# A change to a kernel

A Trainium2 kernel in raw Bass. Each change is traced through the code before it is run; then its result is given, and at the end why.

## The kernel

This version passes the check below. Parts that the changes do not touch are left out, as marked.

~~~python
from contextlib import ExitStack
import numpy as np
import concourse.bass as bass
from concourse import mybir
ALU = mybir.AluOpType
ACT = mybir.ActivationFunctionType
AX = mybir.AxisListType
F32 = mybir.dt.float32
BF16 = mybir.dt.bfloat16
I32 = mybir.dt.int32
F16 = mybir.dt.float16
U8 = mybir.dt.uint8
F8 = mybir.dt.float8e4
P = 128
D = 128
BANK = 512
EPS_LN = 1e-5
ROUND = 12582912.0
UNIT = 2.0 ** -9
LAYERS = 3
SAGE = ("W1l", "W1r", "W2l", "W2r", "W3l", "W3r")
GINE = ("We1", "We2", "Wu1", "Wu2")
class Shapes:
    def __init__(self, n_nodes, n_edges):
        self.N, self.E = n_nodes, n_edges
        self.NP = 125
        self.NB = n_nodes // self.NP
        self.EP = 125
        self.TG = 5
        self.NG = n_edges // (self.EP * self.TG)
        self.NT = self.NG * self.TG
        assert self.NP * self.NB == n_nodes and self.NT * self.EP == n_edges and self.NG % 2 == 1
        self.CH = -(-n_nodes // BANK)
        self.NBC = 4
        self.NC = -(-self.NB // self.NBC)
# ... lines 36 to 46 left out
        self.DT = 2
# ... lines 48 to 51 left out
        self.NX = 27
# ... lines 53 to 55 left out
    def cols(self, c):
        return c * self.NBC * self.NP, self.node_end[c]
    def pieces(self, g):
        lo, hi = self.window[g]
        return [(c, max(lo, self.cols(c)[0]), min(hi, self.node_end[c])) for c in range(self.NC)
                if max(lo, self.cols(c)[0]) < min(hi, self.node_end[c])]
    def blocks(self, c):
        return range(c * self.NBC, min(self.NB, (c + 1) * self.NBC))
class Plan:
    LEAD = 5
    PARTS = 3
    RATE = 2.3
    AFTER = 9
# ... lines 69 to 82 stand in the diff
            l, q = n // s.NC, n % s.NC
            if l == 0:
                counted = min(s.build_group[q] + 10, e)
                self.put("count", counted, q)
# ... lines 87 to 90 left out
            self.put("mix", o, n)
            if l + 1 < LAYERS:
# ... lines 93 to 107 stand in the diff
    def put(self, name, slot, i):
        self.at.setdefault((name, slot), []).append(i)
    def due(self, name, slot):
        return self.at.get((name, slot), [])
    def dve(self, slot):
        return min(slot + self.LEAD, max(slot, self.GB))
    def turn(self, slot, k):
        self.put("turn", slot, k)
        self.put("high", slot, k)
        self.put("rest", self.dve(slot), k)
    def dense(self, s):
        ends, slot, budget = [], 0, 0.0
# ... lines 120 to 133 left out
RING = 10
SB_RING = 5
PS_RING = 2
def carve(base, offset, dims, dt):
    size = {F32: 4, I32: 4, F16: 2, BF16: 2, U8: 1}[dt]
    n = size
    for d in dims:
        n *= d
    v = base[:, offset:offset + n]
    if dt != U8:
        v = v.bitcast(dt)
    if len(dims) == 2:
        v = v.rearrange("p (a b) -> p a b", b=dims[1])
# ... lines 147 to 153 stand in the diff
    U, KEPT = 5, 3
# ... lines 155 to 160 stand in the diff
    END = G + STORE + 1
    with ExitStack() as ctx:
        k = {}
        def sb(name, shape, dt=F32):
            k[name] = ctx.enter_context(nc.sbuf_tensor("f_" + name, shape, dt))
            return k[name]
        ps = ctx.enter_context(nc.psum_tensor("f_ps", [P, 8 * BANK], F32))
        ident, mean, cent = sb("ident", [P, P]), sb("mean", [P, P]), sb("cent", [P, P])
        weights = {n: sb(n, [P, D]) for n in SAGE + GINE}
        col = {n: sb(n, [P, 1]) for n in ("b1", "b2", "b3", "bu1", "bu2", "eps1", "epsln")}
        be1, unit = sb("be1", [P, D]), sb("unit", [P, 1])
        be2, be2rest, be2parts = sb("be2", [P, D]), sb("be2rest", [P, D]), sb("be2parts", [P, 3, D], BF16)
        ones = sb("ones", [P, P], BF16)
        src_idx = sb("src_idx", [P, NT], I32)
        first, last = sb("first", [1, NT], I32), sb("last", [1, NT], I32)
        key, low = sb("key", [P, NT]), sb("low", [P, NT])
        dst_abs = sb("dst_abs", [P, NT])
        next_key = sb("next_key", [P, NT], F16)
        iota = sb("iota", [P, CHUNK], F16)
        xT, hT, rcntT = sb("xT", [P, N]), sb("hT", [P, N]), sb("rcntT", [P, N])
        parts = sb("parts", [P, 2 * 3, NB, D], BF16)
        work = sb("work", [P, 2, CHUNK])
        rest = sb("rest", [P, 2, s.NBC * D])
        c25 = sb("c25", [P, N], U8)
        flag = sb("flag", [P, 4])
        adj = sb("adj", [P, NB, -(-(N + s.DW) // 4) * 4], U8)
        flat = adj[:, :, :].rearrange("p b n -> p (b n)")
        region = sb("region", [P, 19968], U8)[:, :]
        keys, o = carve(region, 0, (U, KEYS), F16)
        lows, o = carve(region, o, (U, s.DT, P), F16)
        nexts, o = carve(region, o, (s.DG, NB), F16)
        iota_i, _ = carve(region, 0, (CHUNK,), I32)
# ... lines 193 to 202 stand in the diff
        onehot, o = carve(flat, o, (OH, T, W), F32)
        aT, o = carve(flat, o, (2, CHUNK), F32)
        order, o = carve(flat, o, (2, NT), I32)
# ... lines 206 to 228 stand in the diff
        gathered = [sem(f"gathered{i}") for i in range(RW)]
        z_ready, pre_ready, msg_ready = sem("z_ready"), sem("pre_ready"), sem("msg_ready")
        oh_ready, agg_done, taken = sem("oh_ready"), sem("agg_done"), sem("taken")
        node_mixed, node_summed, up_mixed, up_active, down_mixed, node_added, stored = (
            sem("node_mixed"), sem("node_summed"), sem("up_mixed"), sem("up_active"), sem("down_mixed"),
# ... lines 234 to 236 left out
            return (g % KEPT) * BANK
# ... lines 238 to 247 stand in the diff
            lo, hi = s.cols(c)
            return hi - lo
# ... lines 250 to 257 stand in the diff
        def rest_rows(j):
            return rest[0:NP, j % 2, 0:len(s.blocks(j % NC)) * D]
        def t_rows(c):
            return ps[0:NP, T_PS:T_PS + len(s.blocks(c)) * D]
# ... lines 262 to 270 left out
        def node_ps(c, i):
            o = (2 * ((G - 2) % ZS) + i) * BANK if c == NC - 1 else (2 * ZS + AG + i) * BANK
            return ps[:, o:o + width(c)]
        def node_due(g, offset):
            return [c for c in range(NC) if s.node_group[c] + offset == g]
        block = ctx.enter_context(nc.Block())
# ... lines 277 to 286 stand in the diff
                sp.dma_start(col[n][:, :], t["L1_gnn_" + n].rearrange("(d a) -> d a", a=1)).then_inc(small_in, 16)
            sp.dma_start(col["eps1"][:, :], t["L1_gnn_eps"].partition_broadcast(P)).then_inc(small_in, 16)
            sp.dma_start(be1[:, :], t["L1_gnn_be1"].partition_broadcast(P)).then_inc(small_in, 16)
            sp.dma_start(be2[:, :], t["L1_gnn_be2"].partition_broadcast(P)).then_inc(small_in, 16)
# ... lines 291 to 293 left out
            sp.wait_ge(eye, 5)
            for q in range(NC):
                lo, hi = s.cols(q)
                sp.wait_ge(kept, s.build_group[q] + 1)
                sp.dma_start(counts[:, lo:hi].rearrange("(a b) n -> a b n", a=1),
# ... lines 299 to 304 stand in the diff
            for c in range(NC):
                b = s.blocks(c)
                sp.wait_ge(rows_kept, c + 1)
# ... lines 308 to 313 stand in the diff
                if EA <= g < G:
# ... lines 315 to 321 left out
        def _(pool):
# ... lines 323 to 332 left out
            pool.memset(lows[:, :, :, EVEN:P - 1], 0.0).then_inc(made, 1)
            pool.memset(lows[:, :, :, P - 1:P], 1.0).then_inc(made, 1)
            pool.wait_ge(eye, 2)
            pool.tensor_tensor(cent[:, :], ident[:, :], mean[:, :], ALU.subtract).then_inc(eye, 1)
            pool.memset(ones[:, :], 1.0).then_inc(eye, 1)
# ... lines 338 to 344 stand in the diff
            pool.wait_ge(rows_out[0], 16 * ((NC + 1) // 2))
# ... lines 346 to 355 left out
        def _(dve):
            n = [0]
            def step(ins):
# ... lines 359 to 379 stand in the diff
                slot, tt = g % U, g * s.DT
                if g == s.DG:
                    dve.tensor_scalar(keys[0:EP, slot, 0:s.DW * NB], iota[0:EP, 0:s.DW * NB], key[0:EP, tt:tt + 1],
# ... lines 383 to 392 left out
            def next_onehots(i):
                a, b = i * s.NX, min(s.DG, (i + 1) * s.NX)
                wide = [EP, b - a, NB]
                dve.tensor_tensor(
                    nexts[0:EP, a:b, :],
# ... lines 398 to 427 stand in the diff
                                  ALU.mult).then_inc(agg_kept, 1)
# ... lines 429 to 462 stand in the diff
            dve.tensor_scalar(be2[:, :], be2[:, :], 1.0 / UNIT, None, ALU.mult).then_inc(be2_ready, 1)
# ... lines 464 to 471 left out
            def window_onehots(g):
                lo, hi = s.window[g]
                if g >= OH:
                    dve.wait_ge(agg_done, g - OH + 1)
                for j in range(T):
# ... lines 477 to 486 stand in the diff
                                         op0=ALU.add, op1=ALU.add).then_inc(node_added, 1)
            def check_input():
                F, L = first[0:1, :], last[0:1, :]
# ... lines 490 to 529 left out
            def keep_flag():
# ... lines 531 to 537 stand in the diff
            window_onehots(1)
            check_input()
# ... lines 540 to 545 stand in the diff
                    node_add(c)
                if g < G:
# ... lines 548 to 553 left out
                    dve.tensor_tensor(pre[0:EP, g % PM, :], z_group(g), rows[0:EP, g % RW, :],
                                      ALU.add).then_inc(pre_ready, 1)
# ... lines 556 to 566 stand in the diff
                tt = g * s.DT
                base = act.value_load(first[0:1, tt:tt + 1], min_val=0, max_val=N - 1)
                act.wait_ge(summed, g + 1)
                if g:
                    act.wait_ge(kept, g)
# ... lines 572 to 591 stand in the diff
                    act.wait_ge(small_in, 16 * 9)
                act.wait_ge(mixed, i + 1)
                act.activation(at(hT, c), ps[:, O_PS:O_PS + width(c)], ACT.Relu,
                               bias=col[f"b{l + 1}"][:, 0:1]).then_inc(active, 1)
# ... lines 596 to 609 stand in the diff
                    if c >= 2:
                        act.wait_ge(node_mixed, c - 1)
                    act.copy(aT[:, c % 2, 0:width(c)], agg_ps(c, *s.cols(c))).then_inc(taken, 1)
# ... lines 613 to 621 left out
        def _(pe):
            pe.wait_ge(eye, 4)
            pe.wait_ge(made, 3)
            def sum_group(g):
# ... lines 626 to 632 left out
                if g:
                    pe.wait_ge(nexts_in, (g - 1) // s.NX + 1)
                    ins = pe.matmul(ps[:, o:o + NB], lows[0:EP, (g - 1) % U, 1, :], nexts[0:EP, g - 1, :], start=False,
                                    stop=False, skip_group_check=True)
                if g < s.DG:
# ... lines 638 to 681 stand in the diff
                    else:
                        pe.wait_ge(x2_ready, i - 2 * NC)
                o = ps[:, O_PS:O_PS + width(c)]
# ... lines 685 to 691 stand in the diff
                if c >= 2:
                    pe.wait_ge(rows_kept, c - 1)
                for i, b in enumerate(s.blocks(c)):
                    o = rows_ps(c) + i * D
                    ins = pe.matmul(ps[0:NP, o:o + D], hT[:, b * NP:(b + 1) * NP], weights["We1"][:, :], start=True,
                                    stop=True)
                ins.then_inc(rows_mixed, 1)
            def dense_unit(i, b, p):
                l, c = i // NC, i % NC
                lo, hi = s.cols(c)
# ... lines 702 to 710 stand in the diff
                ins = pe.matmul(ps[:, dense_ps(i):dense_ps(i) + width(c)], parts[0:NP, (l % 2) * 3 + p, b, :],
                                adj[0:NP, b, lo:hi].bitcast(F8), start=b == 0 and p == 0,
                                stop=b == NB - 1 and p == 2)
                if b == NB - 1 and p == 2:
                    ins.then_inc(dense_done, 1)
            for slot in range(plan.slots):
                if slot < GB:
# ... lines 718 to 727 stand in the diff
                    mix_layer(i)
                for j in plan.due("turn", slot):
                    turn(j)
# ... lines 731 to 792 left out
    def sem(name):
        taken.append(nc.alloc_semaphore(prefix + name))
        return taken[-1]
# ... lines 796 to 806 left out
        sem = semaphores(nc, ctx, name)
# ... lines 808 to 817 left out
            def step(ins):
                n[0] += 1
                ins.then_inc(dn, 1)
                dve.wait_ge(dn, n[0])
# ... lines 822 to 837 left out
        sem = semaphores(nc, ctx, name)
        turned, kept, mixed, out_ready, stored = sem("t"), sem("k"), sem("m"), sem("o"), sem("s")
# ... lines 840 to 912 left out
    first, n_ch = chunks
# ... lines 914 to 916 left out
    LEAD = RING - 1
    TC = s.TG + 1
    dst = k["dst_abs"]
    with ExitStack() as ctx:
        def sb(n, shape, dt=F32):
            return ctx.enter_context(nc.sbuf_tensor(name + n, shape, dt))
        sem = semaphores(nc, ctx, name)
# ... lines 924 to 942 left out
                def step(i, j):
                    pool.wait_ge(slot_ready, i * RING + j + 1)
                    pool.sem_inc(started, 1)
                    pool.indirect_dma_start(
                        out=rows[0:s.EP, j, :], out_offset=None, in_=table,
                        in_offset=bass.IndirectOffsetOnAxis(ap=slot_idx[0:s.EP, j:j + 1], axis=0),
                    ).then_inc(gathered[j], 16)
# ... lines 950 to 967 left out
                dve.tensor_copy(slot_idx[0:s.EP, 0:LEAD], k["src_idx"][0:s.EP, 0:LEAD]).then_inc(slot_ready, LEAD)
            def step(i, j):
                tt = i * RING + j
                dve.wait_ge(agg_done, tt + 1)
                for c in range(n_ch):
                    w = chunk(s, first + c)
                    ins = dve.tensor_scalar(onehot[0:s.EP, c * BANK:c * BANK + w], k["iota"][0:s.EP, 0:w],
                                            float((first + c) * BANK), dst[0:s.EP, bass.ds(tt, 1)],
                                            ALU.add, ALU.is_equal)
                ins.then_inc(oh_ready, 1)
                if kind != "count":
                    q = (j + LEAD) % RING
                    dve.tensor_copy(slot_idx[0:s.EP, q:q + 1],
                                    k["src_idx"][0:s.EP, bass.ds(tt + LEAD, 1)]).then_inc(slot_ready, 1)
                if gine:
                    dve.wait_ge(z_ready, tt + 1 + TC)
                    dve.wait_ge(gathered[j], (i + 1) * 16)
                    dve.wait_ge(msg_ready, tt + 1)
                    dve.tensor_tensor(pre[0:s.EP, j % R, :], z_ps(j), rows[0:s.EP, j, :],
                                      ALU.add).then_inc(pre_ready, 1)
# ... lines 988 to 992 left out
                def step(i, j):
                    tt = i * RING + j
                    act.wait_ge(pre_ready, tt + 1 + R)
                    act.wait_ge(agg_done, tt + 1)
                    act.activation(msg[0:s.EP, j % R, :], pre[0:s.EP, j % R, :], ACT.Gelu).then_inc(msg_ready, 1)
# ... lines 998 to 1010 left out
            def step(i, j):
                tt = i * RING + j
                if gine:
                    a = ahead(s, i, j, 1)
                    if a:
                        mix(*a)
                pe.wait_ge(oh_ready, tt + 2)
                if gine:
                    pe.wait_ge(msg_ready, tt + 1 + R)
                    message = msg[0:s.EP, j % R, :]
                elif sage:
                    pe.wait_ge(gathered[j], (i + 1) * 16)
                    message = rows[0:s.EP, j, :]
                else:
                    message = k["ones"][0:s.EP, :]
                for c in range(n_ch):
                    w = chunk(s, first + c)
                    ins = pe.matmul(k["ps"][:, c * BANK:c * BANK + w], message, onehot[0:s.EP, c * BANK:c * BANK + w],
                                    start=False, stop=False, skip_group_check=True)
                ins.then_inc(agg_done, 1)
# ... lines 1031 to 1048 left out
        sem = semaphores(nc, ctx, f"nodes{layer}_")
        mean_ready, mixed, new_ready, turned, rows_ready, stored = (
            sem("mean_ready"), sem("mixed"), sem("new_ready"), sem("turned"), sem("rows_ready"), sem("stored"))
# ... lines 1052 to 1054 left out
        def cols(name, c):
            return k[name][:, c * BANK:c * BANK + chunk(s, c)]
# ... lines 1057 to 1096 left out
        sem = semaphores(nc, ctx, "gine_nodes_")
        msg_mixed, u_ready, v_mixed, v_ready, y_mixed, y_ready, turned, out_ready, stored = (
            sem("msg_mixed"), sem("u_ready"), sem("v_mixed"), sem("v_ready"), sem("y_mixed"),
            sem("y_ready"), sem("turned"), sem("out_ready"), sem("stored"))
# ... lines 1101 to 1103 left out
        def cols(name, c):
            return k[name][:, c * BANK:c * BANK + chunk(s, c)]
# ... lines 1106 to 1109 left out
                dve.scalar_tensor_tensor(out=cols("rcntT", c), in0=cols("hT", c), scalar=k["eps1"][:, 0:1],
                                         in1=cols("ps", c), op0=ALU.mult, op1=ALU.add).then_inc(u_ready, 1)
# ... lines 1112 to 1154 left out
def load_general(nc, s, t, k):
    names = ([(n, "L0_gnn_" + n + "T") for n in SAGE] + [(n, "L1_gnn_" + n) for n in GINE])
    with ExitStack() as ctx:
        sem = semaphores(nc, ctx)
        loaded, made, ready = sem("general_loaded"), sem("general_made"), sem("general_ready")
        iota_i = ctx.enter_context(nc.sbuf_tensor("iota_i2", [P, BANK], I32))
# ... lines 1161 to 1192 left out
            dve.tensor_copy(k["dst_abs"][0:s.EP, :], dst_i[0:s.EP, :])
            dve.tensor_scalar(k["eps1"][:, :], k["eps1"][:, :], 1.0, None, ALU.add)
def general_path(nc, s, t, table, outT):
    with ExitStack() as ctx:
# ... lines 1197 to 1200 left out
        k["ps"] = ctx.enter_context(nc.psum_tensor("ps", [P, 8 * BANK], F32))
        tensors(ident=([P, P], F32), hn=([P, s.NB * D], F32), eps1=([P, 1], F32), ones=([P, P], F32),
                src_idx=([P, s.NT + RING], I32), dst_abs=([P, s.NT], F32), iota=([P, BANK], F32),
                zeros=([P, BANK], BF16), cnt1=([1, s.N], F32), hT=([P, s.N], F32), aT=([P, s.N], F32),
                rcntT=([P, s.N], F32), x=([P, s.NB * D], F32), **{n: ([P, D], F32) for n in SAGE + GINE},
                **{n: ([P, 1], F32) for n in ("b1c", "b2c", "b3c", "bu1")},
                **{n: ([1, D], F32) for n in ("be1", "be2", "bu2")})
# ... lines 1208 to 1225 left out
        gine_nodes(nc, s, k, outT)
def gnn_kernel(nc, t, outT):
# ... lines 1228 to 1237 stand in the diff
                e.nop()
            general_path(nc, s, t, table, outT)
def layouts(inputs):
    a = {n: np.ascontiguousarray(v) for n, v in inputs.items()}
    src, dst = a.pop("src"), a.pop("dst")
# ... lines 1243 to 1246 left out
    a["firsts"] = np.stack([dst[tiles // 2 * 250], dst[np.minimum((tiles + 1) // 2 * 250, dst.size - 1)]]).reshape(-1)
    a["tile_first"], a["tile_last"] = dst[None, 0::125], dst[None, 124::125]
# ... lines 1249 to 1269 left out
~~~

## The check

Each version is built for the chip and then run in the instruction-level simulator with its race detector on. The run must end, and the outputs must be finite and agree with the reference within bounds. A version can fail by a data race, a semaphore race, a deadlock, NaN or inf, wrong values, a read of memory that it has not written, or a refusal by the build. The simulator fills memory that was never written with NaN and refuses most reads of bytes that still belong to an earlier tile.

## Change 1, to the kernel above

~~~diff
--- before.py
+++ after.py
@@ -69,14 +69,18 @@
     def __init__(self, s):
         self.GB = s.GB
         self.at = {}
+        for b in range(s.NB):
+            self.put("stat", b // 2, b)
+        std = (s.NB - 1) // 2 - self.LEAD + 1
+        self.put("std0", std, 0)
+        self.put("inv0", self.dve(std), 0)
+        for b in range(s.NB):
+            self.put("relu0", std + 1 + b, b)
         for c in range(s.NC):
-            a = 2 + 4 * c
-            self.put("cent", a, c)
-            self.put("square", a + 1, c)
-            self.put("var", a + 2, c)
-            self.put("std", a + 3, c)
-            self.put("norm", self.dve(a + 3), c)
-            self.turn(self.dve(a + 3) + 1, c)
+            ready = std + 1 + s.blocks(c)[-1]
+            self.put("high", ready, c)
+            self.put("turn", ready + 1, c)
+            self.put("keep", ready + 1, c)
         self.units = {}
         ends = self.dense(s)
         for n, e in enumerate(ends):
@@ -93,15 +97,14 @@
                 self.put("relu", o, n)
                 self.turn(o + 3 if o + 3 < s.GB else o + 1, n + s.NC)
             else:
-                m = s.NC + q
                 self.put("residual", o, q)
-                self.put("cent", o + 1, m)
-                self.put("square", o + 1, m)
-                self.put("var", o + 2, m)
-                self.put("std", o + 2, m)
-                self.put("norm", o + 2, m)
-                self.put("rows", o + 3, q)
-                self.put("rows_add", o + 3, q)
+                self.put("cent", o + 1, q)
+                self.put("square", o + 1, q)
+                self.put("var", o + 2, q)
+                self.put("std", o + 2, q)
+                self.put("inv", o + 2, q)
+                self.put("rows", o + 2, q)
+                self.put("rows_add", o + 2, q)
         self.slots = 1 + max(slot for _, slot in self.at)
         for g in range(0, s.GB, s.NX):
             self.put("nexts", max(0, g - 6), g // s.NX)
@@ -147,7 +150,7 @@
     if len(dims) == 3:
         v = v.rearrange("p (a b c) -> p a b c", b=dims[1], c=dims[2])
     return v, offset + -(-n // 32) * 32
-def fast_path(nc, s, t, table, counts, outT, spill):
+def fast_path(nc, s, t, table, counts, inv, outT, spill):
     plan = Plan(s)
     NC, NB, NP, EP, GB, NT, N = s.NC, s.NB, s.NP, s.EP, s.GB, s.NT, s.N
     T, G, W = s.TG, s.NG, s.W
@@ -155,6 +158,8 @@
     EVEN = NP + NP % 2
     KEYS = s.A_COLS + s.DW * NB - s.B_FROM
     CHUNK = s.NBC * NP
+    HALF = 3 * s.NBC
+    HEAD = s.DT * s.NX
     EA, RW, ZS, PM, OH, AG = 4, 4, 2, 3, 3, 2
     AHEAD = 1
     TAKE, MIX, SUM, UP, ACTIVE, DOWN, ADD, STORE = 1, 2, 3, 3, 3, 4, 5, 9
@@ -193,10 +198,11 @@
         ea, o = carve(region, 0, (EA, T * EP), F32)
         late, o = carve(region, o, (2, CHUNK), F32)
         grows, o = carve(region, o, (2, s.NBC * D), F32)
-        dst_idx, o = carve(flat, 0, (NT,), I32)
-        firsts, o = carve(flat, o, (2, NT), I32)
-        quot, o = carve(flat, o, (NT,), F32)
-        tmp, o = carve(flat, o, (3, NT), F32)
+        early = rcntT[:, :].bitcast(U8)
+        dst_idx, o = carve(early, 0, (NT,), I32)
+        firsts, o = carve(early, o, (2, NT), I32)
+        quot, o = carve(early, o, (NT,), F32)
+        tmp, o = carve(early, o, (3, NT), F32)
         rows, o = carve(flat, 0, (RW, T * D), F32)
         pre, o = carve(flat, o, (PM, T * D), F32)
         msg, o = carve(flat, o, (PM, T * D), F32)
@@ -206,23 +212,35 @@
         order_gt, o = carve(flat, o, (NT,), F32)
         viol, o = carve(flat, o, (4 * NT,), F32)
         bound, o = carve(flat, o, (2, G), F32)
+        rstdT, o = carve(flat, o, (N,), F32)
         uT = rcntT
+        x_rows = parts[:, 3:6, :, :].rearrange("p a b d -> p (a b d)")[:, 0:2 * NB * D].bitcast(F32).rearrange(
+            "p (b d) -> p b d", d=D)
+        stats = sb("stats", [P, NB, 6])
+        moments = sb("moments", [P, NB, 2])
+        std0, shift0 = sb("std0", [P, NB]), sb("shift0", [P, NB])
+        cinv, rstd = sb("cinv", [P, NB]), sb("rstd", [P, NB])
         sem = semaphores(nc, ctx, "f_")
         idx_in, first_in, dst_in, small_in, sage_in, gine_in = (
             sem("idx_in"), sem("first_in"), sem("dst_in"), sem("small_in"), sem("sage_in"), sem("gine_in"))
-        x_in = [sem(f"x_in{c}") for c in range(NC)]
-        made, eye, keyed, rel_ready = sem("made"), sem("eye"), sem("keyed"), sem("rel_ready")
+        x_in, xT_in = [sem(f"x_in{i}") for i in range(2)], sem("xT_in")
+        made, eye, keyed = sem("made"), sem("eye"), sem("keyed")
         chain = sem("chain")
         onehots, nexts_in, summed, kept = sem("onehots"), sem("nexts_in"), sem("summed"), sem("kept")
+        moment, made0, std0_ready, scaled0, normed0, hT_kept = (sem("moment"), sem("made0"), sem("std0_ready"), sem("scaled0"),
+                                                         sem("normed0"), sem("hT_kept"))
         centred, squared, var_ready, std_ready, inverted, normed = (
             sem("centred"), sem("squared"), sem("var_ready"), sem("std_ready"), sem("inverted"), sem("normed"))
+        rest0 = sem("rest0")
         turned, high, rest_ready, mid, lowest = (sem("turned"), sem("high"), sem("rest_ready"), sem("mid"),
                                                  sem("lowest"))
         dense_done, agg_kept, mixed, active, x2_ready = (sem("dense_done"), sem("agg_kept"), sem("mixed"),
                                                          sem("active"), sem("x2_ready"))
         count_out = sem("count_out")
         count_in = [sem(f"count_in{i}") for i in range(2)]
-        counted, clipped, rcnt_ready = sem("counted"), sem("clipped"), sem("rcnt_ready")
+        counted, clipped, rcnt_ready, inv_out = sem("counted"), sem("clipped"), sem("rcnt_ready"), sem("inv_out")
+        rcnt_in = [sem(f"rcnt_in{i}") for i in range(2)]
+        rstd_out, rstd_in, h_scaled = sem("rstd_out"), sem("rstd_in"), sem("h_scaled")
         rows_mixed, rows_kept = sem("rows_mixed"), sem("rows_kept")
         rows_out = [sem(f"rows_out{i}") for i in range(2)]
         ea_in = [sem(f"ea_in{i}") for i in range(EA)]
@@ -238,10 +256,7 @@
         def dense_ps(n):
             return (3 + n % 2) * BANK
         O_PS, T_PS, COUNT_PS = 5 * BANK, 6 * BANK, 7 * BANK
-        def cent_ps(m):
-            return (7, 4)[m % 2] * BANK if m < NC else 7 * BANK
-        def var_ps(m):
-            return (5, 3)[m % 2] * BANK if m < NC else 6 * BANK
+        CENT_PS, VAR_PS = 7 * BANK, 6 * BANK
         def rows_ps(q):
             return (q % 2) * BANK
         def width(c):
@@ -250,8 +265,15 @@
         def at(a, c):
             lo, hi = s.cols(c)
             return a[:, lo:hi]
-        def spread(m):
-            return (work if m < NC else late)[:, m % 2, 0:width(m % NC)]
+        def h_rows(c):
+            b = s.blocks(c)
+            return x_rows[0:NP, b[0]:b[-1] + 1, :].rearrange("p b d -> p (b d)")
+        def columns(a, c):
+            b = s.blocks(c)
+            return a[0:NP, b[0]:b[-1] + 1]
+        def in_nodes(a, c):
+            lo, hi = s.cols(c)
+            return a[lo:hi]
         def part(l, i, c):
             b = s.blocks(c)
             return parts[0:NP, (l % 2) * 3 + i, b[0]:b[-1] + 1, :].rearrange("p b d -> p (b d)")
@@ -277,10 +299,10 @@
         @block.sync
         def _(sp):
             sp.dma_start(src_idx[:, :], t["src_pt"]).then_inc(idx_in, 16)
-            sp.dma_start(first[:, :], t["tile_first"]).then_inc(first_in, 16)
-            sp.dma_start(dst_idx[0:EP, :], t["dst_pt"]).then_inc(dst_in, 16)
             sp.dma_start(firsts[0:EP, :, :].rearrange("p a n -> p (a n)"),
                          t["firsts"].partition_broadcast(EP)).then_inc(dst_in, 16)
+            sp.dma_start(dst_idx[0:EP, :], t["dst_pt"]).then_inc(dst_in, 16)
+            sp.dma_start(first[:, :], t["tile_first"]).then_inc(first_in, 16)
             for n in ("b1", "b2", "b3"):
                 sp.dma_start(col[n][:, :], t["L0_gnn_" + n].rearrange("(d a) -> d a", a=1)).then_inc(small_in, 16)
             for n in ("bu1", "bu2"):
@@ -299,6 +321,11 @@
                              adj[P - 1:P, :, lo:hi]).then_inc(count_out, 16)
                 sp.wait_ge(count_out, 16 * (q + 1))
                 sp.dma_start(c25[0:NB, lo:hi], counts[:, lo:hi]).then_inc(count_in[q % 2], 16)
+                sp.wait_ge(rcnt_ready, q + 1)
+                sp.dma_start(in_nodes(inv, q).rearrange("(b p) -> p b", p=NP), columns(cinv, q),
+                             allow_slow_non_contiguous=True).then_inc(inv_out, 16)
+                sp.wait_ge(inv_out, 16 * (q + 1))
+                sp.dma_start(at(rcntT, q), in_nodes(inv, q).partition_broadcast(P)).then_inc(rcnt_in[q % 2], 16)
             sp.wait_ge(summed, GB)
             for g in range(EA):
                 sp.dma_start(ea[:, g, :], t["edge_attr_T"][g * P:(g + 1) * P, :]).then_inc(ea_in[g], 16)
@@ -308,6 +335,10 @@
                 sp.dma_start(table[b[0] * NP:(b[-1] + 1) * NP, :].rearrange("(b p) d -> p b d", p=NP),
                              grows[0:NP, c % 2, 0:len(b) * D].rearrange("p (b d) -> p b d", d=D)
                              ).then_inc(rows_out[c % 2], 16)
+            sp.dma_start(inv.rearrange("(b p) -> p b", p=NP), rstd[0:NP, :],
+                         allow_slow_non_contiguous=True).then_inc(rstd_out, 16)
+            sp.wait_ge(rstd_out, 16)
+            sp.dma_start(rstdT[:, :], inv.partition_broadcast(P)).then_inc(rstd_in, 16)
             sp.dma_start(order[0:EP, 0, :], t["dst_rows"]).then_inc(order_in, 16)
             sp.dma_start(order[0:EP, 1, :], t["dst_next"]).then_inc(order_in, 16)
             for g in range(END):
@@ -338,7 +369,12 @@
             pool.memset(c25[:, :], 0).then_inc(eye, 1)
             for j in range(LAYERS * NC):
                 l, c = j // NC, j % NC
-                pool.wait_ge(rest_ready, j + 1)
+                if l == 0:
+                    pool.wait_ge(high, j + 1)
+                    pool.tensor_tensor(rest_rows(j), h_rows(c), part(0, 0, c), ALU.subtract).then_inc(rest0, 1)
+                    pool.wait_ge(rest0, j + 1)
+                else:
+                    pool.wait_ge(rest_ready, j - NC + 1)
                 pool.tensor_copy(part(l, 1, c), rest_rows(j)).then_inc(mid, 1)
                 pool.wait_ge(mid, j + 1)
                 pool.tensor_tensor(part(l, 2, c), rest_rows(j), part(l, 1, c), ALU.subtract).then_inc(lowest, 1)
@@ -359,21 +395,34 @@
                 n[0] += 1
                 ins.then_inc(keyed, 1)
                 dve.wait_ge(keyed, n[0])
-            dve.wait_ge(idx_in, 16)
-            step(dve.tensor_scalar(tmp[0:EP, 0, :], src_idx[0:EP, :], -float(NP // 2), 1.0 / NP, ALU.add, ALU.mult))
-            step(dve.tensor_scalar(tmp[0:EP, 1, :], tmp[0:EP, 0, :], ROUND, None, ALU.add))
-            step(dve.tensor_scalar(quot[0:EP, :], tmp[0:EP, 1, :], ROUND, None, ALU.subtract))
-            step(dve.scalar_tensor_tensor(out=low[0:EP, :], in0=quot[0:EP, :], scalar=-float(NP),
-                                          in1=src_idx[0:EP, :], op0=ALU.mult, op1=ALU.add))
-            dve.wait_ge(dst_in, 32)
-            step(dve.tensor_tensor(tmp[0:EP, 0, :], dst_idx[0:EP, :], firsts[0:EP, 0, :], ALU.subtract))
-            step(dve.scalar_tensor_tensor(out=key[0:EP, :], in0=tmp[0:EP, 0, :], scalar=float(NB),
-                                          in1=quot[0:EP, :], op0=ALU.mult, op1=ALU.add))
-            step(dve.tensor_tensor(tmp[0:EP, 1, :], dst_idx[0:EP, :], firsts[0:EP, 1, :], ALU.subtract))
-            step(dve.scalar_tensor_tensor(out=tmp[0:EP, 2, :], in0=tmp[0:EP, 1, :], scalar=float(NB),
-                                          in1=quot[0:EP, :], op0=ALU.mult, op1=ALU.add))
-            step(dve.tensor_scalar(next_key[0:EP, :], tmp[0:EP, 2, :], -1.0, None, ALU.max))
-            dve.tensor_copy(dst_abs[0:EP, :], dst_idx[0:EP, :]).then_inc(rel_ready, 1)
+            def edge_keys(a, b):
+                src, dst = src_idx[0:EP, a:b], dst_idx[0:EP, a:b]
+                t0, t1, t2, q = tmp[0:EP, 0, a:b], tmp[0:EP, 1, a:b], tmp[0:EP, 2, a:b], quot[0:EP, a:b]
+                step(dve.tensor_scalar(t0, src, -float(NP // 2), 1.0 / NP, ALU.add, ALU.mult))
+                step(dve.tensor_scalar(t1, t0, ROUND, None, ALU.add))
+                step(dve.tensor_scalar(q, t1, ROUND, None, ALU.subtract))
+                step(dve.scalar_tensor_tensor(out=low[0:EP, a:b], in0=q, scalar=-float(NP), in1=src, op0=ALU.mult,
+                                              op1=ALU.add))
+                dve.wait_ge(dst_in, 32)
+                step(dve.tensor_tensor(t0, dst, firsts[0:EP, 0, a:b], ALU.subtract))
+                step(dve.scalar_tensor_tensor(out=key[0:EP, a:b], in0=t0, scalar=float(NB), in1=q, op0=ALU.mult,
+                                              op1=ALU.add))
+                step(dve.tensor_tensor(t1, dst, firsts[0:EP, 1, a:b], ALU.subtract))
+                step(dve.scalar_tensor_tensor(out=t2, in0=t1, scalar=float(NB), in1=q, op0=ALU.mult, op1=ALU.add))
+                step(dve.tensor_scalar(next_key[0:EP, a:b], t2, -1.0, None, ALU.max))
+                step(dve.tensor_copy(dst_abs[0:EP, a:b], dst))
+            def moments_of(b):
+                if b in (0, HALF):
+                    dve.wait_ge(x_in[b // HALF], 16)
+                dve.bn_stats(stats[0:NP, b, :], x_rows[0:NP, b, :]).then_inc(moment, 1)
+                dve.wait_ge(moment, b + 1)
+                dve.bn_aggr(moments[0:NP, b, :], stats[0:NP, b, :]).then_inc(made0, 1)
+            def invert0():
+                dve.wait_ge(std0_ready, 1)
+                dve.reciprocal(std0[0:NP, :], std0[0:NP, :]).then_inc(scaled0, 1)
+                dve.wait_ge(scaled0, 1)
+                dve.scalar_tensor_tensor(out=shift0[0:NP, :], in0=moments[0:NP, :, 0], scalar=-1.0, in1=std0[0:NP, :],
+                                         op0=ALU.mult, op1=ALU.mult).then_inc(scaled0, 1)
             def key_onehots(g):
                 if g >= U - 1:
                     dve.wait_ge(summed, g - U + 2)
@@ -398,30 +447,25 @@
                     iota[0:EP, 0:NB].rearrange("p (a b) -> p a b", a=1).to_broadcast(wide),
                     next_key[0:EP, 2 * a + 1:2 * b:2].rearrange("p (g a) -> p g a", a=1).to_broadcast(wide),
                     ALU.is_equal).then_inc(nexts_in, 1)
-            def normalise(m):
-                c = m % NC
-                dve.wait_ge(std_ready, m + 1)
-                dve.reciprocal(spread(m), spread(m)).then_inc(inverted, 1)
-                dve.wait_ge(inverted, m + 1)
-                dve.scalar_tensor_tensor(out=at(hT, c), in0=ps[:, cent_ps(m):cent_ps(m) + width(c)], scalar=0.0,
-                                         in1=spread(m), op0=ALU.max, op1=ALU.mult).then_inc(normed, 1)
+            def invert(c):
+                dve.wait_ge(std_ready, c + 1)
+                dve.reciprocal(columns(rstd, c), columns(rstd, c)).then_inc(inverted, 1)
             def split_rest(j):
                 l, c = j // NC, j % NC
                 dve.wait_ge(high, j + 1)
-                if j >= 2:
-                    dve.wait_ge(lowest, j - 1)
+                dve.wait_ge(lowest, j - 1)
                 dve.tensor_tensor(rest_rows(j), t_rows(c), part(l, 0, c), ALU.subtract).then_inc(rest_ready, 1)
             def reciprocal_counts(q):
                 dve.wait_ge(counted, q + 1)
-                dve.tensor_scalar(at(rcntT, q), ps[:, COUNT_PS:COUNT_PS + width(q)], UNIT, None,
+                dve.tensor_scalar(columns(cinv, q), columns(ps[:, COUNT_PS:COUNT_PS + NB], q), UNIT, None,
                                   ALU.max).then_inc(clipped, 1)
                 dve.wait_ge(clipped, q + 1)
-                dve.reciprocal(at(rcntT, q), at(rcntT, q)).then_inc(rcnt_ready, 1)
+                dve.reciprocal(columns(cinv, q), columns(cinv, q)).then_inc(rcnt_ready, 1)
             def mean_rows(i):
                 c = i % NC
                 dve.wait_ge(dense_done, i + 1)
                 if i < NC:
-                    dve.wait_ge(rcnt_ready, c + 1)
+                    dve.wait_ge(rcnt_in[c % 2], 16 * (c // 2 + 1))
                 if i >= 2:
                     dve.wait_ge(mixed, i - 1)
                 dve.tensor_tensor(work[:, i % 2, 0:width(c)], ps[:, dense_ps(i):dense_ps(i) + width(c)], at(rcntT, c),
@@ -429,34 +473,43 @@
             def add_residual(c):
                 if c == 0:
                     dve.wait_ge(small_in, 16 * 9)
+                    dve.wait_ge(xT_in, 16)
                 dve.wait_ge(mixed, 2 * NC + c + 1)
                 dve.scalar_tensor_tensor(out=at(xT, c), in0=ps[:, O_PS:O_PS + width(c)], scalar=col["b3"][:, 0:1],
                                          in1=at(xT, c), op0=ALU.add, op1=ALU.add).then_inc(x2_ready, 1)
             def keep_rows(c):
-                nb = len(s.blocks(c))
                 dve.wait_ge(rows_mixed, c + 1)
+                dve.wait_ge(inverted, c + 1)
                 if c >= 2:
                     dve.wait_ge(rows_out[c % 2], 16 * (c // 2))
-                dve.tensor_tensor(grows[0:NP, c % 2, 0:nb * D].rearrange("p (b d) -> p b d", d=D),
-                                  ps[0:NP, rows_ps(c):rows_ps(c) + nb * D].rearrange("p (b d) -> p b d", d=D),
-                                  be1[0:NP, :].rearrange("p (a d) -> p a d", a=1).to_broadcast([NP, nb, D]),
-                                  ALU.add).then_inc(rows_kept, 1)
+                for i, b in enumerate(s.blocks(c)):
+                    ins = dve.scalar_tensor_tensor(
+                        out=grows[0:NP, c % 2, i * D:(i + 1) * D],
+                        in0=ps[0:NP, rows_ps(c) + i * D:rows_ps(c) + (i + 1) * D], scalar=rstd[0:NP, b:b + 1],
+                        in1=be1[0:NP, :], op0=ALU.mult, op1=ALU.add)
+                ins.then_inc(rows_kept, 1)
+            dve.wait_ge(idx_in, 16)
+            edge_keys(0, HEAD)
             dve.wait_ge(made, 3)
             for slot in range(plan.slots):
                 for i in plan.due("nexts", slot):
                     next_onehots(i)
                 if slot < GB:
                     key_onehots(slot)
-                for m in plan.due("norm", slot):
-                    normalise(m)
-                for j in plan.due("rest", slot):
-                    split_rest(j)
+                if slot == 1:
+                    edge_keys(HEAD, NT)
+                for b in plan.due("stat", slot):
+                    moments_of(b)
+                for _ in plan.due("inv0", slot):
+                    invert0()
                 for q in plan.due("rcnt", slot):
                     reciprocal_counts(q)
                 for i in plan.due("agg", slot):
                     mean_rows(i)
                 for c in plan.due("residual", slot):
                     add_residual(c)
+                for c in plan.due("inv", slot):
+                    invert(c)
                 for c in plan.due("rows_add", slot):
                     keep_rows(c)
             dve.tensor_scalar(col["eps1"][:, :], col["eps1"][:, :], 1.0, None, ALU.add).then_inc(be2_ready, 1)
@@ -477,10 +530,15 @@
                     ins = dve.tensor_scalar(onehot[0:EP, g % OH, j, 0:hi - lo], iota[0:EP, 0:hi - lo], float(lo),
                                             dst_abs[0:EP, g * T + j:g * T + j + 1], ALU.add, ALU.is_equal)
                 ins.then_inc(oh_ready, 1)
+            def node_scale(c):
+                if c == 0:
+                    dve.wait_ge(rstd_in, 16)
+                dve.scalar_tensor_tensor(out=at(uT, c), in0=at(hT, c), scalar=col["eps1"][:, 0:1], in1=at(rstdT, c),
+                                         op0=ALU.mult, op1=ALU.mult).then_inc(h_scaled, 1)
             def node_sum(c):
                 dve.wait_ge(node_mixed, c + 1)
-                dve.scalar_tensor_tensor(out=at(uT, c), in0=at(hT, c), scalar=col["eps1"][:, 0:1], in1=node_ps(c, 0),
-                                         op0=ALU.mult, op1=ALU.add).then_inc(node_summed, 1)
+                dve.wait_ge(h_scaled, c + 1)
+                dve.tensor_tensor(at(uT, c), at(uT, c), node_ps(c, 0), ALU.add).then_inc(node_summed, 1)
             def node_add(c):
                 dve.wait_ge(down_mixed, c + 1)
                 dve.scalar_tensor_tensor(out=at(xT, c), in0=node_ps(c, 0), scalar=col["bu2"][:, 0:1], in1=at(xT, c),
@@ -531,7 +589,6 @@
                 dve.wait_ge(flagged, 10)
                 dve.tensor_scalar(spill[0:1, 0:1], ps[0:1, 7 * BANK:7 * BANK + 1], 0.5, None,
                                   ALU.is_gt).then_inc(flagged, 1)
-            dve.wait_ge(rel_ready, 1)
             dve.wait_ge(be2_ready, 6)
             dve.wait_ge(small_in, 16 * 9)
             window_onehots(0)
@@ -540,6 +597,8 @@
             for g in range(END):
                 if g == 2:
                     keep_flag()
+                if 3 <= g < 3 + NC:
+                    node_scale(g - 3)
                 for c in node_due(g, SUM):
                     node_sum(c)
                 for c in node_due(g, ADD):
@@ -556,11 +615,13 @@
             dve.wait_ge(flagged, 11)
         @block.scalar
         def _(act):
-            act.dma_start(at(xT, 0), at(t["xT"], 0)).then_inc(x_in[0], 16)
-            for c in range(1, NC):
-                act.dma_start(at(xT, c), at(t["xT"], c)).then_inc(x_in[c], 16)
+            act.dma_start(x_rows[0:NP, 0:HALF, :], t["x"][0:HALF * NP, :].rearrange("(b p) d -> p b d", p=NP)
+                          ).then_inc(x_in[0], 16)
+            act.dma_start(x_rows[0:NP, HALF:NB, :], t["x"][HALF * NP:N, :].rearrange("(b p) d -> p b d", p=NP)
+                          ).then_inc(x_in[1], 16)
             for n in SAGE:
                 act.dma_start(weights[n][:, :], t["L0_gnn_" + n + "T"]).then_inc(sage_in, 16)
+            act.dma_start(xT[:, :], t["xT"]).then_inc(xT_in, 16)
             act.wait_ge(first_in, 16)
             act.wait_ge(eye, 4)
             def keep_block(g):
@@ -572,20 +633,41 @@
                 act.copy(adj[:, :, bass.ds(base, s.DW)],
                          ps[:, build_ps(g):build_ps(g) + s.DW * NB].rearrange("p (w b) -> p b w", b=NB)
                          ).then_inc(kept, 1)
-            def square(m):
-                act.wait_ge(centred, m + 1)
-                act.activation(spread(m), ps[:, cent_ps(m):cent_ps(m) + width(m % NC)], ACT.Square
-                               ).then_inc(squared, 1)
-            def root(m):
-                act.wait_ge(var_ready, m + 1)
-                act.activation(spread(m), ps[:, var_ps(m):var_ps(m) + width(m % NC)], ACT.Sqrt,
-                               bias=col["epsln"][:, 0:1]).then_inc(std_ready, 1)
+            def root0():
+                act.wait_ge(made0, NB)
+                act.activation(std0[0:NP, :], moments[0:NP, :, 1], ACT.Sqrt, bias=col["epsln"][0:NP, 0:1]
+                               ).then_inc(std0_ready, 1)
+            def normalise0(b):
+                act.wait_ge(scaled0, 2)
+                act.activation(x_rows[0:NP, b, :], x_rows[0:NP, b, :], ACT.Relu, bias=shift0[0:NP, b:b + 1],
+                               scale=std0[0:NP, b:b + 1]).then_inc(normed0, 1)
+            def square(c):
+                act.wait_ge(centred, c + 1)
+                o = ps[:, CENT_PS:CENT_PS + width(c)]
+                if c >= 2:
+                    act.wait_ge(var_ready, c - 1)
+                act.activation(late[:, c % 2, 0:width(c)], o, ACT.Square).then_inc(squared, 1)
+                act.activation(at(hT, c), o, ACT.Relu).then_inc(normed, 1)
+            def root(c):
+                act.wait_ge(var_ready, c + 1)
+                act.activation(columns(rstd, c), columns(ps[:, VAR_PS:VAR_PS + NB], c), ACT.Sqrt,
+                               bias=col["epsln"][0:NP, 0:1]).then_inc(std_ready, 1)
             def split_high(j):
                 l, c = j // NC, j % NC
-                act.wait_ge(turned, j + 1)
+                if l == 0:
+                    act.wait_ge(normed0, s.blocks(c)[-1] + 1)
+                else:
+                    act.wait_ge(turned, j + 1)
+                if l == 1:
+                    act.wait_ge(lowest, NC)
                 if l == 2:
                     act.wait_ge(dense_done, NC)
-                act.copy(part(l, 0, c), t_rows(c)).then_inc(high, 1)
+                act.copy(part(l, 0, c), t_rows(c) if l else h_rows(c)).then_inc(high, 1)
+            def keep_turned(c):
+                nb = len(s.blocks(c))
+                act.wait_ge(turned, c + 1)
+                act.copy(at(hT, c).rearrange("f (b p) -> f b p", p=NP),
+                         ps[:, T_PS:T_PS + nb * D].rearrange("f (b p) -> f b p", p=D)[:, :, 0:NP]).then_inc(hT_kept, 1)
             def activate(i):
                 l, c = i // NC, i % NC
                 if i == 0:
@@ -596,14 +678,20 @@
             for slot in range(plan.slots):
                 if slot < GB:
                     keep_block(slot)
-                for m in plan.due("square", slot):
-                    square(m)
-                for m in plan.due("std", slot):
-                    root(m)
+                for _ in plan.due("std0", slot):
+                    root0()
+                for b in plan.due("relu0", slot):
+                    normalise0(b)
+                for c in plan.due("square", slot):
+                    square(c)
+                for c in plan.due("std", slot):
+                    root(c)
                 for i in plan.due("relu", slot):
                     activate(i)
                 for j in plan.due("high", slot):
                     split_high(j)
+                for c in plan.due("keep", slot):
+                    keep_turned(c)
             for g in range(END):
                 for c in node_due(g, TAKE):
                     act.wait_ge(agg_done, s.node_group[c] + 1)
@@ -638,44 +726,49 @@
                     ins = pe.matmul(ps[:, o + s.B_FROM:o + s.DW * NB], lows[0:EP, slot, 1, :],
                                     keys[0:EP, slot, s.A_COLS:KEYS], start=False, stop=True, skip_group_check=True)
                 ins.then_inc(summed, 1)
-            def centre(m):
-                c, o = m % NC, cent_ps(m)
-                if m < NC:
-                    pe.wait_ge(x_in[c], 16)
-                    if m >= 2:
-                        pe.wait_ge(normed, m - 1)
-                else:
-                    pe.wait_ge(x2_ready, c + 1)
-                    pe.wait_ge(normed, m)
-                pe.matmul(ps[:, o:o + width(c)], cent[:, :], at(xT, c), start=True, stop=True).then_inc(centred, 1)
-            def variance(m):
-                c, o = m % NC, var_ps(m)
-                pe.wait_ge(squared, m + 1)
-                pe.matmul(ps[:, o:o + width(c)], mean[:, :], spread(m), start=True, stop=True).then_inc(var_ready, 1)
+            def centre(c):
+                pe.wait_ge(x2_ready, c + 1)
+                if c:
+                    pe.wait_ge(normed, c)
+                pe.matmul(ps[:, CENT_PS:CENT_PS + width(c)], cent[:, :], at(xT, c), start=True, stop=True
+                          ).then_inc(centred, 1)
+            def variance(c):
+                lo, hi = s.cols(c)
+                pe.wait_ge(squared, c + 1)
+                for b in s.blocks(c):
+                    ins = pe.matmul(ps[0:NP, VAR_PS + b:VAR_PS + b + 1], late[:, c % 2, b * NP - lo:(b + 1) * NP - lo],
+                                    mean[:, 0:1], start=True, stop=True)
+                ins.then_inc(var_ready, 1)
             def turn(j):
                 l, c = j // NC, j % NC
                 if l:
                     pe.wait_ge(active, j - NC + 1)
                 else:
-                    pe.wait_ge(normed, j + 1)
-                if j:
-                    pe.wait_ge(rest_ready, j)
+                    pe.wait_ge(normed0, s.blocks(c)[-1] + 1)
+                if j > NC:
+                    pe.wait_ge(rest_ready, j - NC)
+                elif j:
+                    pe.wait_ge(hT_kept, j)
                 for i, b in enumerate(s.blocks(c)):
-                    ins = pe.transpose(ps[0:NP, T_PS + i * D:T_PS + (i + 1) * D], hT[:, b * NP:(b + 1) * NP],
-                                       ident[:, :])
+                    if l:
+                        ins = pe.transpose(ps[0:NP, T_PS + i * D:T_PS + (i + 1) * D], hT[:, b * NP:(b + 1) * NP],
+                                           ident[:, :])
+                    else:
+                        ins = pe.transpose(ps[:, T_PS + i * D:T_PS + i * D + NP], x_rows[0:NP, b, :],
+                                           ident[0:NP, 0:NP])
                 ins.then_inc(turned, 1)
             def count(q):
-                lo, hi = s.cols(q)
                 pe.wait_ge(count_in[q % 2], 16 * (q // 2 + 1))
-                if q:
-                    pe.wait_ge(clipped, q)
-                pe.matmul(ps[:, COUNT_PS:COUNT_PS + width(q)], ones[:, :], c25[:, lo:hi].bitcast(F8), start=True,
-                          stop=True).then_inc(counted, 1)
+                for b in s.blocks(q):
+                    ins = pe.matmul(ps[0:NP, COUNT_PS + b:COUNT_PS + b + 1], c25[:, b * NP:(b + 1) * NP].bitcast(F8),
+                                    ones[:, 0:1], start=True, stop=True)
+                ins.then_inc(counted, 1)
             def mix_layer(i):
                 l, c = i // NC, i % NC
                 pe.wait_ge(agg_kept, i + 1)
                 if i == 0:
                     pe.wait_ge(sage_in, 16 * len(SAGE))
+                    pe.wait_ge(hT_kept, NC)
                 else:
                     if i <= 2 * NC:
                         pe.wait_ge(active, i)
@@ -685,7 +778,7 @@
                 pe.matmul(o, weights[f"W{l + 1}l"][:, :], work[:, i % 2, 0:width(c)], start=True, stop=False)
                 pe.matmul(o, weights[f"W{l + 1}r"][:, :], at(hT, c), start=False, stop=True).then_inc(mixed, 1)
             def mix_rows(c):
-                pe.wait_ge(normed, NC + c + 1)
+                pe.wait_ge(normed, c + 1)
                 if c == 0:
                     pe.wait_ge(gine_in, 16 * len(GINE))
                     pe.wait_ge(kept, GB)
@@ -702,9 +795,7 @@
                 if b == 0 and p == 0:
                     if i < NC:
                         pe.wait_ge(kept, s.build_group[c] + 1)
-                    if i < 2:
-                        pe.wait_ge(normed, NC)
-                    else:
+                    if i >= 2:
                         pe.wait_ge(agg_kept, i - 1)
                 if c == 0 and b % s.NBC == 0 and p == 0:
                     pe.wait_ge(lowest, l * NC + b // s.NBC + 1)
@@ -718,10 +809,10 @@
                     sum_group(slot)
                 for i, b, p in plan.units.get(slot, []):
                     dense_unit(i, b, p)
-                for m in plan.due("cent", slot):
-                    centre(m)
-                for m in plan.due("var", slot):
-                    variance(m)
+                for c in plan.due("cent", slot):
+                    centre(c)
+                for c in plan.due("var", slot):
+                    variance(c)
                 for q in plan.due("count", slot):
                     count(q)
                 for i in plan.due("mix", slot):
@@ -1228,10 +1319,11 @@
     s = Shapes(t["x"].shape[0], t["edge_attr_T"].shape[0] // D * t["edge_attr_T"].shape[1])
     table = nc.dram_tensor("table", (s.N, D), F32, kind="Internal").ap()
     counts = nc.dram_tensor("counts", (s.NB, s.N), U8, kind="Internal").ap()
+    inv = nc.dram_tensor("inv", (s.N,), F32, kind="Internal").ap()
     engines = (nc.sync, nc.gpsimd, nc.scalar, nc.vector, nc.tensor)
     with ExitStack() as ctx:
         spill = ctx.enter_context(nc.sbuf_tensor("spill", [1, 1], I32))
-        fast_path(nc, s, t, table, counts, outT, spill)
+        fast_path(nc, s, t, table, counts, inv, outT, spill)
         again = nc.values_load(spill[0:1, 0:1], min_val=0, max_val=1)
         with nc.If(again):
             for e in engines:
~~~

### Trace

1. The diff in order.
   - `Plan.__init__`: layer-0 entries become stat, std0, inv0, relu0, high, turn and keep. The final-layer norm becomes inv, and rows moves to o+2.
   - `fast_path` gains a DRAM vector `inv`, `HALF` = 12 and `HEAD` = 2·27 = 54.
   - Edge scratch moves from `flat` (adj) to `early` (rcntT). `rstdT` is carved in `flat`, and `x_rows` aliases parts 3 and 4.
   - New tensors: stats, moments, std0, shift0, cinv, rstd.
   - New semaphores: moment, made0, std0_ready, scaled0, normed0, hT_kept, rest0, xT_in, inv_out, rcnt_in[2], rstd_out, rstd_in, h_scaled. `rel_ready` is gone.
   - PSUM: CENT is bank 7, VAR bank 6, and counts are one column per block in bank 7.
   - SP sends cinv and rstd through `inv`. Pool forms the layer-0 rest. DVE, ACT and PE functions follow, with `node_scale` split from `node_sum`.

2. Edge scratch. `early` holds 7·NT words inside rcntT's N words. N and NT are not printed, so the fit cannot be summed. Is anything still read from it when rcntT is written? `sp.wait_ge(rcnt_ready, q + 1)` precedes the rcntT DMA, and `reciprocal_counts` comes after `edge_keys(HEAD, NT)` in slot 1 on DVE, where every `step` waits on `keyed`. That closes it.
   - `next_onehots(0)` in slot 0 reads next_key columns 1..53, inside HEAD.
   - Slots 0 and 1 read key columns 0..3. Slot 1's tail comes before slot 2, and nexts 1 is due at slot 21.
   - `dst_abs` is now written by a waited `step`, which replaces `rel_ready`.

3. Layer-0 slots and deadlock. The last stat is at slot (NB-1)//2 = std+4, while ACT runs `root0` at slot std with `act.wait_ge(made0, NB)`. Can DVE reach std+4 while ACT is held? `key_onehots(std+4)` waits summed ≥ std+4-5+2 = std+1. ACT already waited for that in `keep_block(std)`, so DVE passes. At std+1 ACT waits `scaled0` 2, from DVE slot std+5. That needs summed std+2, which `keep_block(std+1)` has seen. Closed.
   - The second `x_in` wait is at b = 12.

4. `x_rows` lifetimes. `bn_stats` reads finish before `root0` through made0 = NB. `normalise0` then rewrites in place, with scale std0 (reciprocal) and bias -mean·rstd: relu of the normalised row. `split_high` and `turn` wait `normed0` at the chunk's last block + 1; within a slot relu0 precedes high.
   - Layer-1 parts overwrite these bytes. Readers are Pool and ACT's own layer-0 `split_high`, whose `high` Pool waited for, both covered by `act.wait_ge(lowest, NC)`, and PE `turn`, covered by `turned` j+1 > NC. Layer-1 mid and lowest follow `rest_ready`, which follows `high`. Closed.

5. Rest ring. Pool writes rest_rows(j), waits `rest0`, copies mid, waits `mid`, subtracts. Across the handover DVE writes j = NC after lowest ≥ NC-1, so NC-2, the slot's last user, is done. For Pool's own j+2 overwrite, could another core still read the rows? By then Pool has waited `rest0` and `mid` for j+1, raised by Pool instructions issued after its reads of rest_rows(j), so those reads are done.

6. Bank 6. Layer-0 `turn(c)` writes [128, 125] per block at stride D, and `keep_turned` copies it to hT. `turn(j)` waits hT_kept j for 0 < j ≤ NC, then rest_ready j-NC for j > NC; for j = NC+1 that is 1, the rest of NC. `rest_ready` follows `high`, so both readers are done. `mix_layer(0)` waits hT_kept NC before `activate` can overwrite hT.

7. Counts. `pe.wait_ge(clipped, q)` is removed. Could PE write bank 7 while DVE reads it? `count(q+1)` waits `count_in`, whose DMA SP issues only after `rcnt_ready` q+1 from the previous iteration. The SP chain replaces the wait. The matmul has stationary c25 [128, 125] fp8, moving ones [128, 1] bf16, output [125, 1]; each is a single start=True product, and the skill on PSUM says start clears bits, not data, so earlier columns survive.
   - Could count(q+1) block PE before DVE reaches rcnt(q)? DVE leads PE by a few slots and the build groups of successive chunks lie apart; the rcnt slot's own line is left out.

8. `rcnt_in[q % 2]`. Can increments of q and q+2 mix before `mean_rows(q)` waits? The q+2 transfer needs rcnt_ready q+3, so it is ordered if DVE runs mean_rows(q) before reciprocal_counts(q+2). A chunk's dense work is 3·NB units at RATE 2.3, while count(q+2) follows a build group two chunks on. The lines of `dense` are left out; on the printed rates the ordering is plausible but not proved.
   - Values: cinv[p, b] goes to inv[b·NP+p] and is broadcast over the partitions, matching node columns. `inv_out` is waited in full before the read back.

9. Final norm. `square(c)` writes late and relu(centred) to hT. The old hT reader, mix_layer(2NC+c), is done by x2_ready. late is guarded by var_ready c-1. Bank 7: `centre(c)` waits normed c, after both ACT reads.
   - Bank 6: `variance(c+1)` may meet `root(c)` reading the bank if chunks are one slot apart, because ACT does square(c+1) before root(c) in a shared slot. With chunks two or more slots apart, root(c) precedes square(c+1) on ACT, whose queue the skill calls strict FIFO, and variance waits squared. The last layer takes 3·NB units per chunk against `AFTER = 9`, several slots. Closes on those rates.
   - The variance product contracts 128 features with mean[:, 0:1], giving [125, 1] per block.

10. Rows. hT is unscaled; `keep_rows` multiplies the We1 product by rstd per node and adds be1: (h'·r)·W + be1. It waits `inverted` and `rows_mixed`. The unscaled hT is used afterwards by `node_scale`, which forms hT·(1+eps)·rstdT, then `node_sum` adds. node_scale runs at g = 3.., and node_sum is due no earlier than node_group+3, so `h_scaled` is met in program order for spaced groups.

11. `rstdT` in adj and reuse of `inv`. SP sends rstd after `rows_kept` NC, which follows every dense unit and every `rcnt_in` wait of mean_rows, so adj readers and the earlier inv readers are finished. rstd_out is waited before the broadcast and `rstd_in` before the first read. Its fit after `bound` depends on W and N, not printed.
    - uT = rcntT: the last mean_rows is earlier on DVE, and the last `add_residual` waits `mixed` 3·NC, which PE raises after waiting that mean_rows' `agg_kept`. xT is covered by `xT_in` before residual 0.

12. Weighing. No certain fault was met. The riskiest new access is PE's count write to bank 7 without `clipped`, closed by `sp.wait_ge(rcnt_ready, q + 1)`. What stays open is the rcnt_in pairing and the carve sizes, both resting on unprinted numbers. The forecast is a pass; a semaphore race or a space refusal would be next.

Verdict before the run: it passes the check (chance of passing: 77 in 100).

### Result

The version deadlocked.

~~~text
DeadlockException: Deadlock detected!
simulate(): machine quiescent with 37 timeline(s) still parked — deadlock:
  core 0 I-2540: parked on SemWait { wait: SyncWait { sync_type: semaphore, id: 115, ant_name: Some("f_summed"), wait_mode: sem_ge_imm, wait_value: Some(116), wait_reg: None }, receive_overhead_ns: 7 }
  core 0 I-389: parked on SemWait { wait: SyncWait { sync_type: semaphore, id: 132, ant_name: Some("f_rest_ready"), wait_mode: sem_ge_imm, wait_value: Some(1), wait_reg: None }, receive_overhead_ns: 35 }
[cut]
~~~

## Trying a fix

The cut message shows I-389 waiting for `f_rest_ready` 1 and I-2540 waiting for `f_summed` 116. The only increment of `rest_ready` is in `split_rest`. The change deletes the DVE slot loop's two lines `for j in plan.due("rest", slot):` and `split_rest(j)`; `turn(self, slot, k)` still plans "rest" for layers 1 and 2, but nothing consumes it. `rest_ready` stays 0. Pool at j = NC waits for j - NC + 1 = 1, and PE's `turn(NC + 1)` waits for j - NC = 1. PE therefore stops, and sums behind it never arrive, which likely leaves the 116 unmet. Layer 0 moved its rest to Pool; the later layers still need DVE, as their source is PSUM. The repair restores the call where it stood, before the "rcnt" loop.

~~~diff
--- before.py
+++ after.py
@@ -503,4 +503,6 @@
                 for _ in plan.due("inv0", slot):
                     invert0()
+                for j in plan.due("rest", slot):
+                    split_rest(j)
                 for q in plan.due("rcnt", slot):
                     reciprocal_counts(q)
~~~

Each planned rest from j = NC on now raises `rest_ready` once, giving the j - NC + 1 that Pool expects and the j - NC that PE expects. `split_rest` waits for `high` j + 1 and `lowest` j - 1, so its source and its ring slot are safe. The added waits keep their old place in the slot order. A pass is likely; the risk left is a race in the `rcnt_in` pairing or in the final norm, which the deadlock would have hidden. Chance of passing: 86 in 100.

The patched version passed the check.

The pass confirms that the missing dispatch was the fault. The patch cures it by running the rests of layers 1 and 2 again, adds no wait beyond those in `split_rest`, and gives up no part of the change: layer 0's rest stays on Pool. Where the 116 was marked likely, the try guessed at left-out lines. The patched version was not run on a chip.

## Why change 1 failed

The deciding rule comes from the code: a wait for at least 1 on a semaphore that no executed instruction raises never ends. Before the change, the "rest" loop on DVE served every entry that `turn` files, for all three layers, and so met each such wait.

A chip would hang too (not run); the Trainium skill's page on debugging hangs lists unsatisfiable semaphore waits as a cause.

The trace in hindsight. Step 1 covers the DVE hunk only as "DVE, ACT and PE functions follow" and misses the removed dispatch. Later steps then rely on a call that never happens. Step 5 says "DVE writes j = NC". Step 6 closes bank 6 with "for j = NC+1 that is 1, the rest of NC". Step 4 says that layer-1 mid and lowest "follow `rest_ready`". Each reads the body of `split_rest` and assumes a caller.

The new loop dispatches nexts, stat, inv0, rcnt, agg, residual, inv and rows_add, and no "rest". Matching every name filed by `turn` against the `plan.due` loops would have shown this.

Step 12's "No certain fault was met" is therefore false: this one occurs on every schedule. Step 3's slot arithmetic holds, but it tests only the layer-0 waits for deadlock. The suspicions left open, `rcnt_in` pairing and space, were not the fault: the patched version leaves both as they were and passes.

To carry over. When a change moves one layer's share of a job to another engine and rewrites a slot loop, check that every name the plan still files has a `plan.due` loop. Then check that every semaphore still waited on has an increment in a function that is actually called.
